# Gate weights loaded in half-column pieces, and the last chunk reordered so the final projection is split into two halves overlapped with the tail

A Trainium2 kernel in raw Bass, reviewed for correctness before it was run.

## The reference

~~~python
import numpy as np
import jax
import jax.numpy as jnp
def _softmax(x, axis=-1):
    return jax.nn.softmax(x, axis=axis)
def _gelu(x):
    return jax.nn.gelu(x, approximate=True)
def _silu(x):
    return jax.nn.silu(x)
def _sigmoid(x):
    return jax.nn.sigmoid(x)
def _layernorm(x, axis=-1, eps=1e-05):
    m = jnp.mean(x, axis=axis, keepdims=True)
    v = jnp.var(x, axis=axis, keepdims=True)
    return (x - m) / jnp.sqrt(v + eps)
def _scatter_add(tgt, idx, src, axis=0):
    return tgt.at[idx].add(src)
def _segment_sum(src, seg, n):
    return jax.ops.segment_sum(src, seg, n)
kernel_name = 'mk_recurrent_d1_jaxref_r2_0768df'
def setup_inputs(seed: int=0):
    np.random.seed(seed)
    _w = jnp.asarray
    def _L0_attn_setup():
        import jax, jax.numpy as jnp
        import numpy as np
        B, T, D, R = (8, 1024, 1024, 4)
        key = jax.random.key(seed)
        ks = jax.random.split(key, 9)
        u = jax.random.normal(ks[0], (B, T, D), dtype=jnp.float32)
        a = 3.0 + 0.2 * jax.random.uniform(ks[1], (D,), dtype=jnp.float32)
        b = 0.02 * jax.random.normal(ks[2], (D,), dtype=jnp.float32)
        c = 0.02 * jax.random.normal(ks[3], (D,), dtype=jnp.float32)
        d = 0.02 * jax.random.normal(ks[4], (D,), dtype=jnp.float32)
        gate_w = jax.random.normal(ks[5], (D, D), dtype=jnp.float32) / np.float32(np.sqrt(D))
        gate_b = jnp.zeros((D,), dtype=jnp.float32)
        d_lr_u = 0.02 * jax.random.normal(ks[6], (D, R), dtype=jnp.float32)
        d_lr_v = 0.02 * jax.random.normal(ks[7], (R, D), dtype=jnp.float32)
        return {'u': u, 'a': a, 'b': b, 'c': c, 'd': d, 'gate_w': gate_w, 'gate_b': gate_b, 'd_lr_u': d_lr_u, 'd_lr_v': d_lr_v}
    _L0_attn_in = _L0_attn_setup()
    def _L0_ffn_setup():
        import jax, jax.numpy as jnp
        import numpy as np
        TOP_K = 2
        key = jax.random.key(seed)
        ks = jax.random.split(key, 5)
        B, S, D, INTER, E = (4, 1024, 1024, 1024, 8)
        x = jax.random.normal(ks[0], (B, S, D), dtype=jnp.float32)
        w1 = jax.random.normal(ks[1], (INTER, D), dtype=jnp.float32) * (1.0 / np.sqrt(D))
        w3 = jax.random.normal(ks[2], (INTER, INTER), dtype=jnp.float32) * (1.0 / np.sqrt(INTER))
        w2 = jax.random.normal(ks[3], (D, INTER), dtype=jnp.float32) * (1.0 / np.sqrt(INTER))
        wr = jax.random.normal(ks[4], (E, D), dtype=jnp.float32) * (1.0 / np.sqrt(D))
        return {'x': x, 'w1': w1, 'w3': w3, 'w2': w2, 'wr': wr}
    _L0_ffn_in = _L0_ffn_setup()
    _d = {'L0_attn_u': _L0_attn_in['u'], 'L0_attn_a': _L0_attn_in['a'], 'L0_attn_b': _L0_attn_in['b'], 'L0_attn_c': _L0_attn_in['c'], 'L0_attn_d': _L0_attn_in['d'], 'L0_attn_gate_w': _L0_attn_in['gate_w'], 'L0_attn_gate_b': _L0_attn_in['gate_b'], 'L0_attn_d_lr_u': _L0_attn_in['d_lr_u'], 'L0_attn_d_lr_v': _L0_attn_in['d_lr_v'], 'L0_ffn_w1': _L0_ffn_in['w1'], 'L0_ffn_w3': _L0_ffn_in['w3'], 'L0_ffn_w2': _L0_ffn_in['w2'], 'L0_ffn_wr': _L0_ffn_in['wr']}
    _x0 = _d['L0_attn_u']
    _d['L0_attn_u'] = jax.random.normal(jax.random.fold_in(jax.random.key(seed), 1), (4, 1024, 1024), dtype=_x0.dtype)
    del _x0
    return _d
def reference(L0_attn_u, L0_attn_a, L0_attn_b, L0_attn_c, L0_attn_d, L0_attn_gate_w, L0_attn_gate_b, L0_attn_d_lr_u, L0_attn_d_lr_v, L0_ffn_w1, L0_ffn_w3, L0_ffn_w2, L0_ffn_wr):
    def _L0_attn_ref(u, a, b, c, d, gate_w, gate_b, d_lr_u, d_lr_v):
        import jax, jax.numpy as jnp
        import numpy as np
        B, T, D, R = (8, 1024, 1024, 4)
        Bs, Ts, Ds = u.shape
        rank = d_lr_u.shape[1]
        g = jax.nn.sigmoid(jnp.einsum('btd,ed->bte', u, gate_w) + gate_b)
        u_g = u * g
        aa = jnp.tanh(a)
        u_mean = jnp.mean(u_g, axis=1, keepdims=True)
        d_lr = u_mean @ d_lr_u @ d_lr_v / max(1.0, float(rank))
        d_eff = d + d_lr
        G = jnp.cumprod(jnp.broadcast_to(aa, (Ts, Ds)), axis=0)
        bu = b * u_g
        G_safe = G.at[0].set(jnp.maximum(G[0], 1e-06))
        z = bu / G_safe
        s = G * jnp.cumsum(z, axis=1)
        y = c * s + d_eff * u_g
        return y
    def _L0_ffn_ref(x, w1, w3, w2, wr):
        import jax, jax.numpy as jnp
        import numpy as np
        TOP_K = 2
        B, S, D = x.shape
        xr = x.reshape(-1, D)
        route_probs = jax.nn.softmax(xr @ wr.T, axis=-1)
        routes_k, indices_k = jax.lax.top_k(route_probs, TOP_K)
        gates = routes_k / jnp.sum(routes_k, axis=-1, keepdims=True)
        h = jax.nn.silu(xr @ w1.T)
        h = jax.nn.silu(h @ w3.T)
        h = h @ w2.T
        out = jnp.zeros_like(xr)
        for k in range(TOP_K):
            out = out.at[indices_k[:, k]].add(gates[:, k:k + 1] * h)
        return out.reshape(B, S, D)
    x = L0_attn_u
    xn = _layernorm(x, axis=-1)
    s = _L0_attn_ref(xn, L0_attn_a, L0_attn_b, L0_attn_c, L0_attn_d, L0_attn_gate_w, L0_attn_gate_b, L0_attn_d_lr_u, L0_attn_d_lr_v)
    g = _silu(_L0_ffn_ref(xn, L0_ffn_w1, L0_ffn_w3, L0_ffn_w2, L0_ffn_wr))
    x = x + s * g
    return x
_drawn_inputs = setup_inputs
def setup_inputs(seed=0):
    import zlib
    import numpy as np
    out = dict(_drawn_inputs(seed))
    spreads = {'L0_attn_gate_b': (0.0, 0.8)}
    factors = {'L0_attn_a': 8.0,
     'L0_attn_b': 8.0,
     'L0_attn_c': 8.0,
     'L0_attn_gate_w': 4.385,
     'L0_attn_d_lr_u': 8.0,
     'L0_attn_d_lr_v': 8.0,
     'L0_ffn_w1': 7.842,
     'L0_ffn_w3': 2.955,
     'L0_ffn_wr': 8.0}
    for name, (base, spread) in spreads.items():
        noise = np.random.default_rng([zlib.crc32(name.encode()), seed]).standard_normal(out[name].shape)
        drawn = base * np.exp(spread * noise) if base else spread * noise
        out[name] = jnp.asarray(drawn.astype(out[name].dtype))
    for name, factor in factors.items():
        out[name] = (out[name] * factor).astype(out[name].dtype)
    return out
~~~

## The kernel before

This version passed the check below.

~~~python
from contextlib import ExitStack
import concourse.bass as bass
from concourse import mybir
P = 128
D = 1024
KT = D // P
TOK = 4096
SEQ = 1024
CH = 512
NCH = TOK // CH
TPC = CH // P
E = 8
RANK = 4
EPS = 1e-5
SLOTS = 3
F32 = mybir.dt.float32
F32R = mybir.dt.float32r
U32 = mybir.dt.uint32
ALU = mybir.AluOpType
ACT = mybir.ActivationFunctionType
AX = mybir.AxisListType
CA, CB, CC, CD, CG, CU, CV, CW, CN = 0, 8, 16, 24, 32, 40, 72, 104, 168
class Waiter:
    def __init__(self, eng):
        self.eng = eng
        self.seen = {}
    def __call__(self, sem, value):
        if value > self.seen.get(id(sem), 0):
            self.seen[id(sem)] = value
            self.eng.wait_ge(sem, value)
def plan():
    visits = []
    for t in range(TPC):
        visits.append((t, "X", False))
    for t in range(TPC, 2 * TPC):
        visits.append((t, "H", False))
    for t in range(TPC, TOK // P):
        visits.append((t, "X", True))
    weights = [(m, k) for m in ("g", "w1", "w3", "w2") for k in range(KT)]
    groups, steps = [], []
    second = []
    def mm(*g):
        groups.append(g)
        steps.append(("MM", len(groups) - 1))
        if g[0] == "L2":
            second.append(len(groups) - 1)
    def s(*a):
        steps.append(a)
    s("XA", 0)
    for v in range(TPC):
        if v + 1 < TPC:
            s("XA", v + 1)
        s("XB", v)
        s("XT", v)
    for k in range(KT):
        s("W", k)
    for e in range(KT):
        if e == 0:
            s("XA", TPC)
        if e % 2 == 0:
            s("XB", TPC + e // 2)
            if e < 6:
                s("XA", TPC + e // 2 + 1)
        mm("G", 0, e)
        if e % 2 == 0:
            s("XT", TPC + e // 2)
        else:
            s("W", KT + e // 2)
    for e in range(KT):
        mm("G", 1, e)
        if e % 2 == 0:
            s("W", KT + 4 + e // 2)
    for c in range(NCH):
        nxt = 2 * TPC + c * TPC
        for f in range(KT):
            if f == KT - 1 and c + 1 < NCH:
                s("XA", nxt)
            mm("L1", c, f)
            if c == 0:
                s("W", 2 * KT + f)
                if f < 4:
                    s(f"AT{f}", 0)
            if f == 0 and c > 0:
                s("PH", 8 * c - 1)
            if f == 4:
                s("LG", c)
            if f == 5:
                s("RA", c)
            if f == 6:
                s("RB", c)
        for j in range(TPC):
            if c + 1 < NCH:
                s("XB", nxt + j)
                if j + 1 < TPC:
                    s("XA", nxt + j + 1)
            for h in range(2):
                mm("L2", c, j, h)
                if j + h > 0:
                    s("PH", 8 * c + 2 * j + h - 1)
                if h == 0 and c + 1 < NCH:
                    s("XT", nxt + j)
                if c + 1 == NCH:
                    s("W", 3 * KT + 2 * j + h)
                    if j == 2:
                        s("Y8", h)
    s("PH", 8 * NCH - 1)
    s("FIN", 0)
    return visits, weights, groups, second, steps
def program(nc, x, gwT, w1T, w3T, w2T, small, out):
    visits, weights, groups, second, steps = plan()
    gat = {g: n for n, g in enumerate(groups)}
    items = [(s[0], s[1]) for s in steps if s[0] in ("XA", "W")]
    ring_of = {it: n for n, it in enumerate(items)}
    w_dram = {"g": gwT, "w1": w1T, "w3": w3T, "w2": w2T}
    t_need = [2 * TPC] + [2 * TPC * (c + 2) for c in range(1, NCH)]
    with ExitStack() as ctx:
        def sb(name, shape, dt=F32):
            return ctx.enter_context(nc.sbuf_tensor(name, shape, dt))
        def sem(name):
            return ctx.enter_context(nc.semaphore(name))
        W1h, W1l = sb("W1h", [P, KT, D], F32R), sb("W1l", [P, KT, D], F32R)
        W3h, W3l = sb("W3h", [P, KT, D], F32R), sb("W3l", [P, KT, D], F32R)
        Xh, Xl = sb("Xh", [P, KT, CH], F32R), sb("Xl", [P, KT, CH], F32R)
        Hh, Hl = sb("Hh", [P, KT, CH], F32R), sb("Hl", [P, KT, CH], F32R)
        ring = sb("ring", [P, SLOTS, D])
        xn = sb("xn", [P, D])
        tmp = sb("tmp", [P, 2, CH])
        h2h, h2l = sb("h2h", [P, CH], F32R), sb("h2l", [P, CH], F32R)
        lg16 = sb("lg16", [16, CH])
        cst = sb("cst", [P, CN])
        ident = sb("ident", [P, P])
        ones = sb("ones", [P, P])
        two = sb("two", [16, E])
        iota = sb("iota", [P, E])
        wrr = sb("wrr", [P, KT, 2 * E], F32R)
        st = sb("st", [P, 2, 12])
        mv = sb("mv", [P, 2, 2])
        ve = sb("ve", [P, 2])
        rs = sb("rs", [P, 2])
        mhalf = sb("mhalf", [P, 1])
        L = sb("L", [P, TPC, E])
        m8 = sb("m8", [P, TPC, E])
        ix = sb("ix", [P, TPC, E], U32)
        ixf = sb("ixf", [P, TPC, 2])
        dl = sb("dl", [P, TPC])
        th = sb("th", [P, TPC])
        g12 = sb("g12", [P, 2, TPC])
        Pa = sb("Pa", [P, TPC, E])
        Pb = sb("Pb", [P, TPC, E])
        Pr = sb("Pr", [P, TPC, 2 * E], F32R)
        hb = sb("hb", [P, KT])
        aa = sb("aa", [P, KT])
        us = sb("us", [P, 2, KT])
        um = sb("um", [P, KT])
        pr = sb("pr", [P, KT, RANK])
        prs = sb("prs", [P, RANK])
        rr = sb("rr", [P, RANK])
        de = sb("de", [P, KT])
        ug8 = sb("ug8", [P, KT, E])
        Gt = sb("Gt", [P, KT, E])
        Gi = sb("Gi", [P, KT, E])
        y = sb("y", [P, KT, E])
        oh, ol = (h[:, 0:KT * E].rearrange("p (k e) -> p k e", e=E) for h in (h2h, h2l))
        main = [ctx.enter_context(nc.psum_tensor(f"main{i}", [P, CH], F32)) for i in range(3)]
        tb = [ctx.enter_context(nc.psum_tensor(f"tb{i}", [P, CH], F32)) for i in range(2)]
        lgp = ctx.enter_context(nc.psum_tensor("lgp", [P, CH], F32))
        acc = [ctx.enter_context(nc.psum_tensor(f"acc{i}", [P, CH], F32)) for i in range(2)]
        s_ld = [sem(f"s_ld{i}") for i in range(SLOTS)]
        s_st = [sem(f"s_st{i}") for i in range(SLOTS)]
        s_cp = sem("s_cp")
        s_cst = sem("s_cst")
        s_id = sem("s_id")
        s_po = sem("s_po")
        s_hb = sem("s_hb")
        s_wrh = sem("s_wrh")
        s_wr = sem("s_wr")
        s_dv = sem("s_dv")
        s_mv = sem("s_mv")
        s_rs = sem("s_rs")
        s_xn = sem("s_xn")
        s_T = sem("s_T")
        s_thi = sem("s_thi")
        s_tlo = sem("s_tlo")
        s_whi = sem("s_whi")
        s_wlo = sem("s_wlo")
        s_mm = sem("s_mm")
        s_ev = sem("s_ev")
        s_lo = sem("s_lo")
        s_ph = sem("s_ph")
        s_lg = sem("s_lg")
        s_lge = sem("s_lge")
        s_lgt = sem("s_lgt")
        s_lgc = sem("s_lgc")
        s_dl = sem("s_dl")
        s_th = sem("s_th")
        s_p = sem("s_p")
        s_um = sem("s_um")
        s_ra = sem("s_ra")
        s_att = sem("s_att")
        s_y = sem("s_y")
        s_yt = sem("s_yt")
        s_ye = sem("s_ye")
        s_x8 = sem("s_x8")
        s_f = sem("s_f")
        s_fa = sem("s_fa")
        s_fv = sem("s_fv")
        s_out = sem("s_out")
        NI, NV, NW = len(items), len(visits), len(weights)
        slot_of = [n % SLOTS for n in range(NI)]
        x8_slot, a16_slot, fin_slot = [(NI + i) % SLOTS for i in range(3)]
        a16 = ring[0:16, a16_slot, :]
        x8 = ring[0:E, x8_slot, :]
        fin = ring[0:E, fin_slot, :]
        y8 = xn[0:E, :]
        def loaded(wait, it):
            n = ring_of[it]
            wait(s_ld[n % SLOTS], 16 * (n // SLOTS + 1))
        def dest(v):
            t, where, _ = visits[v]
            hi, lo = (Xh, Xl) if where == "X" else (Hh, Hl)
            return hi, lo, (t % TPC) * P
        def w_dst(w):
            m, k = weights[w]
            hi, lo = (W1h, W1l) if m in ("w1", "w2") else (W3h, W3l)
            return hi[:, k, :], lo[:, k, :]
        def gate_x(c):
            return (Xh, Xl) if c == 0 else (Hh, Hl)
        block = ctx.enter_context(nc.Block())
        @block.sync
        def _(eng):
            wait = Waiter(eng)
            stored = [0] * SLOTS
            def store(n):
                kind, i = items[n]
                if kind != "XA" or not visits[i][2]:
                    return
                t = visits[i][0]
                loaded(wait, items[n])
                eng.dma_start(out[t * P:(t + 1) * P, :], ring[:, slot_of[n], :]).then_inc(s_st[slot_of[n]], 16)
                stored[slot_of[n]] += 16
            def free(n):
                if n < SLOTS:
                    return
                kind, i = items[n - SLOTS] if n - SLOTS < NI else (None, 0)
                if kind == "XA":
                    wait(s_xn, i + 1)
                    if stored[n % SLOTS]:
                        wait(s_st[n % SLOTS], stored[n % SLOTS])
                elif kind == "W":
                    wait(s_wlo, i + 1)
            for n in range(NI):
                free(n)
                kind, i = items[n]
                if kind == "XA":
                    t = visits[i][0]
                    src = x[t * P:(t + 1) * P, :]
                else:
                    m, k = weights[i]
                    src = w_dram[m][k * P:(k + 1) * P, :]
                eng.dma_start(ring[:, slot_of[n], :], src).then_inc(s_ld[slot_of[n]], 16)
                if n >= 1:
                    store(n - 1)
                if (kind, i) == ("W", 2 * KT - 1):
                    eng.dma_start(out[E:CH, :], x[E:CH, :]).then_inc(s_cp, 16)
            store(NI - 1)
            free(NI)
            eng.dma_start(x8, x[0:E, :]).then_inc(s_x8, 16)
            for h in range(2):
                wait(s_f, 2 + h)
                eng.dma_start(out[0:E, h * CH:(h + 1) * CH], fin[:, h * CH:(h + 1) * CH]).then_inc(s_out, 16)
            wait(s_cp, 16)
            for q in range(SLOTS):
                wait(s_st[q], stored[q])
            wait(s_out, 32)
        @block.gpsimd
        def _(eng):
            wait = Waiter(eng)
            eng.memset(ident[:, :], 0.0).then_inc(s_po, 1)
            eng.memset(ones[:, :], 1.0).then_inc(s_id, 1)
            eng.memset(two[:, :], 0.0).then_inc(s_po, 1)
            eng.memset(mhalf[:, :], -0.5).then_inc(s_po, 1)
            wait(s_po, 2)
            eng.affine_select(out=ident[:, :], in_=ident[:, :], compare_op=ALU.not_equal, fill=1.0,
                              base=0, pattern=[[-1, P]], channel_multiplier=1).then_inc(s_id, 1)
            eng.affine_select(out=two[:, :], in_=two[:, :], compare_op=ALU.not_equal, fill=1.0,
                              base=0, pattern=[[-1, E]], channel_multiplier=1).then_inc(s_po, 1)
            wait(s_po, 4)
            eng.affine_select(out=two[:, :], in_=two[:, :], compare_op=ALU.not_equal, fill=1.0,
                              base=-E, pattern=[[-1, E]], channel_multiplier=1).then_inc(s_id, 1)
            eng.iota(iota[:, :], pattern=[[1, E]], base=0, channel_multiplier=0,
                     allow_small_or_imprecise_dtypes=True).then_inc(s_id, 1)
            n = 4
            for v in range(NV):
                b = v % 2
                wait(s_mv, v + 1)
                eng.tensor_scalar(ve[:, b:b + 1], mv[:, b, 1:2], EPS, None, ALU.add).then_inc(s_po, 1)
                n += 1
                wait(s_po, n)
                eng.tensor_tensor(rs[:, b:b + 1], ve[:, b:b + 1], mhalf[:, :], ALU.pow).then_inc(s_rs, 1)
        @block.scalar
        def _(eng):
            wait = Waiter(eng)
            eng.dma_start(cst[:, :], small).then_inc(s_cst, 16)
            wait(s_cst, 16)
            eng.activation(hb[:, :], cst[:, CG:CG + KT], ACT.Copy, scale=0.5).then_inc(s_hb, 1)
            eng.activation(aa[:, :], cst[:, CA:CA + KT], ACT.Tanh).then_inc(s_hb, 1)
            eng.activation(wrr[:, :, 0:E], cst[:, CW:CW + KT * E].rearrange("p (k e) -> p k e", e=E),
                           ACT.Copy).then_inc(s_wrh, 1)
            for kind, i in steps:
                if kind == "W":
                    m, k = weights[i]
                    loaded(wait, (kind, i))
                    if m == "w3":
                        wait(s_mm, gat[("G", 1, KT - 1)] + 1)
                    if m == "w2":
                        wait(s_mm, gat[("L1", NCH - 1, KT - 1)] + 1)
                    eng.activation(w_dst(i)[0], ring[:, slot_of[ring_of[(kind, i)]], :], ACT.Copy).then_inc(s_whi, 1)
                elif kind == "XT":
                    hi, lo, t0 = dest(i)
                    for h in range(2):
                        wait(s_T, 2 * i + h + 1)
                        eng.activation(hi[:, 4 * h:4 * h + 4, t0:t0 + P],
                                       tb[h][:, :].rearrange("p (k t) -> p k t", t=P), ACT.Copy).then_inc(s_thi, 1)
                elif kind == "MM":
                    g = groups[i]
                    wait(s_mm, i + 1)
                    if i >= 2:
                        wait(s_lo, i - 1)
                    ps = main[i % 3][:, :]
                    if g[0] == "G":
                        e = g[2]
                        wait(s_hb, 1)
                        eng.activation(tmp[:, i % 2, :], ps, ACT.Tanh, bias=hb[:, e:e + 1], scale=0.5).then_inc(s_ev, 1)
                        continue
                    eng.activation(tmp[:, i % 2, :], ps, ACT.Silu)
                    if g[0] == "L1":
                        hi = Hh[:, g[2], :]
                    else:
                        hi = h2h[:, :]
                        wait(s_ph, second.index(i))
                    eng.activation(hi, ps, ACT.Silu).then_inc(s_ev, 1)
                elif kind == "LG":
                    wait(s_lg, i + 1)
                    eng.activation(lg16[:, :], lgp[0:16, :], ACT.Copy).then_inc(s_lge, 1)
                elif kind == "RB":
                    wait(s_dl, i + 1)
                    eng.activation(th[:, :], dl[:, :], ACT.Tanh, scale=0.5).then_inc(s_th, 1)
                elif kind == "Y8":
                    wait(s_yt, i + 1)
                    eng.activation(y8[:, i * CH:(i + 1) * CH], lgp[0:E, :], ACT.Copy).then_inc(s_ye, 1)
                elif kind == "FIN":
                    wait(s_ph, 8 * NCH)
                    wait(s_wlo, NW)
                    eng.activation(a16[:, 0:CH], acc[0][0:16, :], ACT.Copy).then_inc(s_fa, 1)
                    wait(s_f, 1)
                    eng.activation(oh, lgp[:, 0:KT * E].rearrange("p (k e) -> p k e", e=E),
                                   ACT.Copy).then_inc(s_fa, 1)
                    for h in range(2):
                        wait(s_mm, len(groups) + h + 1)
                        eng.activation(tmp[0:E, h, :], main[h][0:E, :], ACT.Silu).then_inc(s_fa, 1)
        @block.tensor
        def _(eng):
            wait = Waiter(eng)
            wait(s_id, 4)
            def three(ps, sh, sl, mh, ml, first, last):
                eng.matmul(ps, sh, mh, start=first, stop=False)
                eng.matmul(ps, sh, ml, start=False, stop=False)
                return eng.matmul(ps, sl, mh, start=False, stop=last)
            for kind, i in steps:
                if kind == "XT":
                    wait(s_xn, i + 1)
                    for h in range(2):
                        if i >= 1:
                            wait(s_tlo, 2 * i + h - 1)
                        for q in range(4):
                            k = 4 * h + q
                            mm = eng.transpose(tb[h][:, q * P:(q + 1) * P], xn[:, k * P:(k + 1) * P], ident[:, :])
                        mm.then_inc(s_T, 1)
                elif kind == "MM":
                    g = groups[i]
                    ps = main[i % 3][:, :]
                    if i >= 3:
                        wait(s_ev, i - 2)
                    if g[0] == "G":
                        wait(s_tlo, 2 * TPC * (g[1] + 1))
                    elif g[0] == "L1":
                        wait(s_tlo, t_need[g[1]])
                    for k in range(KT):
                        first, last = k == 0, k == KT - 1
                        if g[0] == "G":
                            mh, ml = gate_x(g[1])
                            e = g[2]
                            wait(s_wlo, k + 1)
                            mm = three(ps, W3h[:, k, e * P:(e + 1) * P], W3l[:, k, e * P:(e + 1) * P],
                                       mh[:, k, :], ml[:, k, :], first, last)
                        elif g[0] == "L1":
                            f = g[2]
                            wait(s_wlo, KT + k + 1)
                            mm = three(ps, W1h[:, k, f * P:(f + 1) * P], W1l[:, k, f * P:(f + 1) * P],
                                       Xh[:, k, :], Xl[:, k, :], first, last)
                        else:
                            c, j, h = g[1:]
                            wait(s_wlo, 2 * KT + k + 1)
                            wait(s_lo, gat[("L1", c, k)] + 1)
                            mm = three(ps, Hh[:, k, j * P:(j + 1) * P], Hl[:, k, j * P:(j + 1) * P],
                                       W3h[:, k, h * CH:(h + 1) * CH], W3l[:, k, h * CH:(h + 1) * CH], first, last)
                    mm.then_inc(s_mm, 1)
                elif kind == "PH":
                    c, j, h = groups[second[i]][1:]
                    wait(s_p, c + 1)
                    wait(s_lo, second[i] + 1)
                    eng.matmul(acc[h][0:16, :], Pr[:, j, :], h2h[:, :], start=(i < 2), stop=False)
                    eng.matmul(acc[h][0:16, :], Pr[:, j, :], h2l[:, :], start=False,
                               stop=(i >= 8 * NCH - 2)).then_inc(s_ph, 1)
                elif kind == "AT1":
                    wait(s_um, 1)
                    eng.matmul(lgp[:, 0:RANK], ones[:, :], prs[:, :], start=True, stop=True).then_inc(s_ra, 1)
                elif kind == "LG":
                    wait(s_wr, 1)
                    wait(s_att, 1)
                    if i >= 1:
                        wait(s_lgc, i)
                    for k in range(KT):
                        eng.matmul(lgp[0:16, :], wrr[:, k, :], Xh[:, k, :], start=(k == 0), stop=False)
                        mm = eng.matmul(lgp[0:16, :], wrr[:, k, :], Xl[:, k, :], start=False, stop=(k == KT - 1))
                    mm.then_inc(s_lg, 1)
                elif kind == "RA":
                    wait(s_lge, i + 1)
                    for j in range(TPC):
                        mm = eng.matmul(lgp[:, j * E:(j + 1) * E], lg16[:, j * P:(j + 1) * P], two[:, :],
                                        start=True, stop=True)
                    mm.then_inc(s_lgt, 1)
                elif kind == "Y8":
                    wait(s_y, 1)
                    wait(s_lgc, NCH)
                    if i:
                        wait(s_ye, i)
                    for q in range(4):
                        mm = eng.matmul(lgp[0:E, q * P:(q + 1) * P], y[:, 4 * i + q, :], ident[:, :],
                                        start=True, stop=True)
                    mm.then_inc(s_yt, 1)
                elif kind == "FIN":
                    wait(s_fa, 1)
                    wait(s_fv, 1)
                    wait(s_ye, 2)
                    for k in range(KT):
                        mm = eng.matmul(lgp[:, k * E:(k + 1) * E], a16[:, k * P:(k + 1) * P], two[:, :],
                                        start=True, stop=True)
                    mm.then_inc(s_f, 1)
                    wait(s_ev, len(groups))
                    wait(s_fa, 2)
                    wait(s_wlo, NW)
                    for h in range(2):
                        ps = main[h][0:E, :]
                        cols = slice(h * CH, (h + 1) * CH)
                        for k in range(KT):
                            eng.matmul(ps, oh[:, k, :], W1h[:, k, cols], start=(k == 0), stop=False)
                            eng.matmul(ps, oh[:, k, :], W1l[:, k, cols], start=False, stop=False)
                        wait(s_fv, 2)
                        for k in range(KT):
                            mm = eng.matmul(ps, ol[:, k, :], W1h[:, k, cols], start=False, stop=(k == KT - 1))
                        mm.then_inc(s_mm, 1)
        @block.vector
        def _(eng):
            wait = Waiter(eng)
            count = [0]
            def link(ins):
                count[0] += 1
                ins.then_inc(s_dv, 1)
                wait(s_dv, count[0])
            def tt(o, a, b, op):
                return eng.tensor_tensor(o, a, b, op)
            wait(s_wrh, 1)
            tt(wrr[:, :, E:2 * E], cst[:, CW:CW + KT * E].rearrange("p (k e) -> p k e", e=E),
               wrr[:, :, 0:E].bitcast(F32), ALU.subtract).then_inc(s_wr, 1)
            def attention():
                wait(s_ra, 1)
                link(eng.tensor_copy(rr[:, :], lgp[:, 0:RANK]))
                dv = cst[:, CV:CV + KT * RANK].rearrange("p (k r) -> p k r", r=RANK)
                link(tt(pr[:, :, :], dv, rr[:, :].unsqueeze(1).to_broadcast([P, KT, RANK]), ALU.mult))
                link(eng.tensor_reduce(de[:, :], pr[:, :, :], AX.X, ALU.add))
                link(eng.scalar_tensor_tensor(de[:, :], de[:, :], 1.0 / max(1.0, float(RANK)), cst[:, CD:CD + KT],
                                              ALU.mult, ALU.add))
                wait(s_hb, 2)
                link(eng.tensor_copy(Gt[:, :, 0], aa[:, :]))
                for t in range(1, E):
                    link(tt(Gt[:, :, t], Gt[:, :, t - 1], aa[:, :], ALU.mult))
                link(eng.tensor_copy(Gi[:, :, :], Gt[:, :, :]))
                link(eng.tensor_scalar(Gi[:, :, 0], Gt[:, :, 0], 1e-6, None, ALU.max))
                link(eng.reciprocal(Gi[:, :, :], Gi[:, :, :]))
                def col(c0):
                    return cst[:, c0:c0 + KT].unsqueeze(2).to_broadcast([P, KT, E])
                link(tt(y[:, :, :], ug8[:, :, :], col(CB), ALU.mult))
                link(tt(y[:, :, :], y[:, :, :], Gi[:, :, :], ALU.mult))
                for t in range(1, E):
                    link(tt(y[:, :, t], y[:, :, t], y[:, :, t - 1], ALU.add))
                link(tt(y[:, :, :], y[:, :, :], Gt[:, :, :], ALU.mult))
                link(tt(y[:, :, :], y[:, :, :], col(CC), ALU.mult))
                link(tt(ug8[:, :, :], ug8[:, :, :], de[:, :].unsqueeze(2).to_broadcast([P, KT, E]), ALU.mult))
                tt(y[:, :, :], y[:, :, :], ug8[:, :, :], ALU.add).then_inc(s_y, 1)
            for kind, i in steps:
                if kind == "XA":
                    b = i % 2
                    src = ring[:, slot_of[ring_of[(kind, i)]], :]
                    loaded(wait, (kind, i))
                    eng.bn_stats(st[:, b, 0:6], src[:, 0:CH])
                    link(eng.bn_stats(st[:, b, 6:12], src[:, CH:D]))
                    eng.bn_aggr(mv[:, b, :], st[:, b, :]).then_inc(s_mv, 1)
                elif kind == "XB":
                    b = i % 2
                    wait(s_rs, i + 1)
                    if i:
                        wait(s_T, 2 * i)
                    eng.tensor_scalar(xn[:, :], ring[:, slot_of[ring_of[("XA", i)]], :], mv[:, b, 0:1], rs[:, b:b + 1],
                                      ALU.subtract, ALU.mult).then_inc(s_xn, 1)
                elif kind == "XT":
                    hi, lo, t0 = dest(i)
                    for h in range(2):
                        wait(s_thi, 2 * i + h + 1)
                        tt(lo[:, 4 * h:4 * h + 4, t0:t0 + P], tb[h][:, :].rearrange("p (k t) -> p k t", t=P),
                           hi[:, 4 * h:4 * h + 4, t0:t0 + P].bitcast(F32), ALU.subtract).then_inc(s_tlo, 1)
                elif kind == "W":
                    wait(s_whi, i + 1)
                    hi, lo = w_dst(i)
                    tt(lo, ring[:, slot_of[ring_of[(kind, i)]], :], hi.bitcast(F32), ALU.subtract).then_inc(s_wlo, 1)
                elif kind == "MM":
                    g = groups[i]
                    if g[0] == "G":
                        c, e = g[1:]
                        hi, lo = gate_x(c)
                        wait(s_tlo, 2 * TPC * (c + 1))
                        link(tt(lgp[:, :], hi[:, e, :].bitcast(F32), lo[:, e, :].bitcast(F32), ALU.add))
                        wait(s_ev, i + 1)
                        ins = eng.scalar_tensor_tensor(lgp[:, :], tmp[:, i % 2, :], 1.0, lgp[:, :], ALU.add, ALU.mult,
                                                       accum_out=us[:, c, e:e + 1])
                        ins.then_inc(s_lo, 1)
                        wait(s_lo, i + 1)
                        if c == 0:
                            link(eng.tensor_scalar(ug8[:, e, :], lgp[:, 0:E], 0.5, None, ALU.mult))
                        continue
                    wait(s_ev, i + 1)
                    hi, lo = (Hh[:, g[2], :], Hl[:, g[2], :]) if g[0] == "L1" else (h2h[:, :], h2l[:, :])
                    tt(lo, tmp[:, i % 2, :], hi.bitcast(F32), ALU.subtract).then_inc(s_lo, 1)
                elif kind == "AT0":
                    link(tt(um[:, :], us[:, 0, :], us[:, 1, :], ALU.add))
                    link(eng.tensor_scalar(um[:, :], um[:, :], 0.5 / SEQ, None, ALU.mult))
                    du = cst[:, CU:CU + KT * RANK].rearrange("p (k r) -> p k r", r=RANK)
                    link(tt(pr[:, :, :], du, um[:, :].unsqueeze(2).to_broadcast([P, KT, RANK]), ALU.mult))
                    eng.tensor_reduce(prs[:, :], pr[:, :, :].rearrange("p k r -> p r k"), AX.X, ALU.add).then_inc(s_um, 1)
                elif kind == "AT2":
                    attention()
                    tt(um[:, :], um[:, :], um[:, :], ALU.mult).then_inc(s_att, 1)
                elif kind == "RA":
                    wait(s_lgt, i + 1)
                    eng.tensor_copy(L[:, :, :], lgp[:, 0:TPC * E].rearrange("p (j e) -> p j e", e=E)).then_inc(s_lgc, 1)
                    wait(s_lgc, i + 1)
                    for j in range(TPC):
                        ins = eng.max(m8[:, j, :], L[:, j, :])
                    link(ins)
                    for j in range(TPC):
                        eng.max_index(ix[:, j, :], m8[:, j, :], L[:, j, :])
                    tt(dl[:, :], m8[:, :, 0], m8[:, :, 1], ALU.subtract).then_inc(s_dl, 1)
                    wait(s_dl, i + 1)
                    link(eng.tensor_copy(ixf[:, :, :], ix[:, :, 0:2]))
                elif kind == "RB":
                    wait(s_th, i + 1)
                    eng.tensor_scalar(g12[:, 0, :], th[:, :], 0.5, 0.5, ALU.mult, ALU.add)
                    link(eng.tensor_scalar(g12[:, 1, :], th[:, :], -0.5, 0.5, ALU.mult, ALU.add))
                    for j in range(TPC):
                        for r, o in ((0, Pa), (1, Pb)):
                            ins = eng.tensor_scalar(o[:, j, :], iota[:, :], ixf[:, j, r:r + 1], g12[:, r, j:j + 1],
                                                    ALU.is_equal, ALU.mult)
                    link(ins)
                    link(tt(Pa[:, :, :], Pa[:, :, :], Pb[:, :, :], ALU.add))
                    link(eng.tensor_copy(Pr[:, :, 0:E], Pa[:, :, :]))
                    tt(Pr[:, :, E:2 * E], Pa[:, :, :], Pr[:, :, 0:E].bitcast(F32), ALU.subtract).then_inc(s_p, 1)
                elif kind == "FIN":
                    wait(s_ph, 8 * NCH)
                    eng.tensor_copy(a16[:, CH:D], acc[1][0:16, :]).then_inc(s_fv, 1)
                    wait(s_fa, 2)
                    tt(ol, lgp[:, 0:KT * E].rearrange("p (k e) -> p k e", e=E), oh.bitcast(F32),
                       ALU.subtract).then_inc(s_fv, 1)
                    wait(s_x8, 16)
                    for h in range(2):
                        cols = slice(h * CH, (h + 1) * CH)
                        wait(s_fa, 3 + h)
                        link(tt(fin[:, cols], tmp[0:E, h, :], y8[:, cols], ALU.mult))
                        tt(fin[:, cols], fin[:, cols], x8[:, cols], ALU.add).then_inc(s_f, 1)
def kernel(**inputs):
    import numpy as np
    import concourse.bacc as bacc
    from concourse.bass_utils import run_bass_kernel_spmd
    nc = bacc.Bacc("TRN2", target_bir_lowering=False, num_devices=1, dynamic_dma_scratch_size=1024)
    t = {k: np.asarray(v) for k, v in inputs.items()}
    def rows(v):
        return np.ascontiguousarray(v.reshape(KT, P, -1).transpose(1, 0, 2).reshape(P, -1))
    small = np.concatenate(
        [rows(t["L0_attn_" + n]) for n in ("a", "b", "c", "d", "gate_b", "d_lr_u")]
        + [rows(t["L0_attn_d_lr_v"].T), rows(t["L0_ffn_wr"].T)], axis=1)
    arrays = {
        "x": np.ascontiguousarray(t["L0_attn_u"].reshape(TOK, D)),
        "gwT": np.ascontiguousarray(t["L0_attn_gate_w"].T),
        "w1T": np.ascontiguousarray(t["L0_ffn_w1"].T),
        "w3T": np.ascontiguousarray(t["L0_ffn_w3"].T),
        "w2T": np.ascontiguousarray(t["L0_ffn_w2"].T),
        "small": np.ascontiguousarray(small),
    }
    args = [nc.dram_tensor(n, a.shape, mybir.dt.from_np(a.dtype), kind="ExternalInput").ap() for n, a in arrays.items()]
    out = nc.dram_tensor("out", (TOK, D), F32, kind="ExternalOutput").ap()
    program(nc, *args, out)
    r = run_bass_kernel_spmd(nc, [arrays], core_ids=[0])
    return r.results[0]["out"].reshape(t["L0_attn_u"].shape)
~~~

## The change

The first gate matmuls should start once half of the gate weight has arrived, so that weight is loaded as eight pieces of two k-tiles by 512 columns, left column half first. In the last chunk the second-layer groups run all row tiles of column half 0 before half 1, so `acc[0]` closes four groups early. Its transpose (`FT 0`) then runs under the remaining work, and the first half of the final w2 contraction (`FM 0`), `PH 63`, `FT 1` and `FM 1` stay on the tail. The transposed operand moves from `h2h`/`h2l` into `wrr`, so its first half does not have to wait for the last `PH`, and `lg16` replaces the ring slot as staging.

~~~diff
--- before.py
+++ after.py
@@ -35,9 +35,10 @@
     for t in range(TPC, 2 * TPC):
         visits.append((t, "H", False))
     for t in range(TPC, TOK // P):
         visits.append((t, "X", True))
-    weights = [(m, k) for m in ("g", "w1", "w3", "w2") for k in range(KT)]
+    weights = [("g", q, h) for h in range(2) for q in range(KT // 2)]
+    weights += [(m, k, 0) for m in ("w1", "w3", "w2") for k in range(KT)]
     groups, steps = [], []
     second = []
     def mm(*g):
         groups.append(g)
@@ -51,26 +52,25 @@
         if v + 1 < TPC:
             s("XA", v + 1)
         s("XB", v)
         s("XT", v)
-    for k in range(KT):
-        s("W", k)
+    for w in range(KT // 2):
+        s("W", w)
     for e in range(KT):
-        if e == 0:
+        if e < KT // 2:
+            s("W", KT // 2 + e)
+        if e == 2:
             s("XA", TPC)
-        if e % 2 == 0:
-            s("XB", TPC + e // 2)
+        if 3 <= e < 7:
+            s("XB", TPC + e - 3)
             if e < 6:
-                s("XA", TPC + e // 2 + 1)
+                s("XA", TPC + e - 2)
         mm("G", 0, e)
-        if e % 2 == 0:
-            s("XT", TPC + e // 2)
-        else:
-            s("W", KT + e // 2)
+        if 3 <= e < 7:
+            s("XT", TPC + e - 3)
     for e in range(KT):
+        s("W", KT + e)
         mm("G", 1, e)
-        if e % 2 == 0:
-            s("W", KT + 4 + e // 2)
     for c in range(NCH):
         nxt = 2 * TPC + c * TPC
         for f in range(KT):
             if f == KT - 1 and c + 1 < NCH:
@@ -87,25 +87,33 @@
             if f == 5:
                 s("RA", c)
             if f == 6:
                 s("RB", c)
-        for j in range(TPC):
-            if c + 1 < NCH:
+        if c + 1 < NCH:
+            for j in range(TPC):
                 s("XB", nxt + j)
                 if j + 1 < TPC:
                     s("XA", nxt + j + 1)
-            for h in range(2):
-                mm("L2", c, j, h)
-                if j + h > 0:
-                    s("PH", 8 * c + 2 * j + h - 1)
-                if h == 0 and c + 1 < NCH:
-                    s("XT", nxt + j)
-                if c + 1 == NCH:
-                    s("W", 3 * KT + 2 * j + h)
-                    if j == 2:
-                        s("Y8", h)
+                for h in range(2):
+                    mm("L2", c, j, h)
+                    if j + h > 0:
+                        s("PH", 8 * c + 2 * j + h - 1)
+                    if h == 0:
+                        s("XT", nxt + j)
+            continue
+        for n in range(2 * TPC):
+            mm("L2", c, n % TPC, n // TPC)
+            s("W", 3 * KT + n)
+            if n > 0:
+                s("PH", 8 * c + n - 1)
+            if n in (2, 3):
+                s("Y8", n - 2)
+            if n == TPC + 1:
+                s("FT", 0)
+    s("FM", 0)
     s("PH", 8 * NCH - 1)
-    s("FIN", 0)
+    s("FT", 1)
+    s("FM", 1)
     return visits, weights, groups, second, steps
 def program(nc, x, gwT, w1T, w3T, w2T, small, out):
     visits, weights, groups, second, steps = plan()
     gat = {g: n for n, g in enumerate(groups)}
@@ -159,9 +167,9 @@
         ug8 = sb("ug8", [P, KT, E])
         Gt = sb("Gt", [P, KT, E])
         Gi = sb("Gi", [P, KT, E])
         y = sb("y", [P, KT, E])
-        oh, ol = (h[:, 0:KT * E].rearrange("p (k e) -> p k e", e=E) for h in (h2h, h2l))
+        oh, ol = wrr[:, :, 0:E], wrr[:, :, E:2 * E]
         main = [ctx.enter_context(nc.psum_tensor(f"main{i}", [P, CH], F32)) for i in range(3)]
         tb = [ctx.enter_context(nc.psum_tensor(f"tb{i}", [P, CH], F32)) for i in range(2)]
         lgp = ctx.enter_context(nc.psum_tensor("lgp", [P, CH], F32))
         acc = [ctx.enter_context(nc.psum_tensor(f"acc{i}", [P, CH], F32)) for i in range(2)]
@@ -206,24 +214,37 @@
         s_fv = sem("s_fv")
         s_out = sem("s_out")
         NI, NV, NW = len(items), len(visits), len(weights)
         slot_of = [n % SLOTS for n in range(NI)]
-        x8_slot, a16_slot, fin_slot = [(NI + i) % SLOTS for i in range(3)]
-        a16 = ring[0:16, a16_slot, :]
+        x8_slot, fin_slot = NI % SLOTS, (NI + 1) % SLOTS
         x8 = ring[0:E, x8_slot, :]
         fin = ring[0:E, fin_slot, :]
         y8 = xn[0:E, :]
+        fps = [main[(len(groups) + 1 + h) % 3] for h in range(2)]
+        def lgo(i):
+            return lgp[:, 4 * i * E:4 * (i + 1) * E].rearrange("p (k e) -> p k e", e=E)
         def loaded(wait, it):
             n = ring_of[it]
             wait(s_ld[n % SLOTS], 16 * (n // SLOTS + 1))
         def dest(v):
             t, where, _ = visits[v]
             hi, lo = (Xh, Xl) if where == "X" else (Hh, Hl)
             return hi, lo, (t % TPC) * P
+        def w_cut(w):
+            m, k, h = weights[w]
+            if m == "g":
+                return slice(2 * k, 2 * k + 2), slice(h * CH, (h + 1) * CH)
+            return slice(k, k + 1), slice(0, D)
+        def w_src(w):
+            ks, cs = w_cut(w)
+            return w_dram[weights[w][0]].rearrange("(k p) n -> p k n", p=P)[:, ks, cs]
+        def w_ring(w):
+            ks, _ = w_cut(w)
+            return ring[:, slot_of[ring_of[("W", w)]], :].rearrange("p (k n) -> p k n", k=ks.stop - ks.start)
         def w_dst(w):
-            m, k = weights[w]
-            hi, lo = (W1h, W1l) if m in ("w1", "w2") else (W3h, W3l)
-            return hi[:, k, :], lo[:, k, :]
+            ks, cs = w_cut(w)
+            hi, lo = (W1h, W1l) if weights[w][0] in ("w1", "w2") else (W3h, W3l)
+            return hi[:, ks, cs], lo[:, ks, cs]
         def gate_x(c):
             return (Xh, Xl) if c == 0 else (Hh, Hl)
         block = ctx.enter_context(nc.Block())
         @block.sync
@@ -252,22 +273,21 @@
                 free(n)
                 kind, i = items[n]
                 if kind == "XA":
                     t = visits[i][0]
-                    src = x[t * P:(t + 1) * P, :]
+                    dst, src = ring[:, slot_of[n], :], x[t * P:(t + 1) * P, :]
                 else:
-                    m, k = weights[i]
-                    src = w_dram[m][k * P:(k + 1) * P, :]
-                eng.dma_start(ring[:, slot_of[n], :], src).then_inc(s_ld[slot_of[n]], 16)
+                    dst, src = w_ring(i), w_src(i)
+                eng.dma_start(dst, src).then_inc(s_ld[slot_of[n]], 16)
                 if n >= 1:
                     store(n - 1)
                 if (kind, i) == ("W", 2 * KT - 1):
                     eng.dma_start(out[E:CH, :], x[E:CH, :]).then_inc(s_cp, 16)
             store(NI - 1)
             free(NI)
             eng.dma_start(x8, x[0:E, :]).then_inc(s_x8, 16)
             for h in range(2):
-                wait(s_f, 2 + h)
+                wait(s_f, 3 + h)
                 eng.dma_start(out[0:E, h * CH:(h + 1) * CH], fin[:, h * CH:(h + 1) * CH]).then_inc(s_out, 16)
             wait(s_cp, 16)
             for q in range(SLOTS):
                 wait(s_st[q], stored[q])
@@ -307,15 +327,15 @@
             eng.activation(wrr[:, :, 0:E], cst[:, CW:CW + KT * E].rearrange("p (k e) -> p k e", e=E),
                            ACT.Copy).then_inc(s_wrh, 1)
             for kind, i in steps:
                 if kind == "W":
-                    m, k = weights[i]
+                    m = weights[i][0]
                     loaded(wait, (kind, i))
                     if m == "w3":
                         wait(s_mm, gat[("G", 1, KT - 1)] + 1)
                     if m == "w2":
                         wait(s_mm, gat[("L1", NCH - 1, KT - 1)] + 1)
-                    eng.activation(w_dst(i)[0], ring[:, slot_of[ring_of[(kind, i)]], :], ACT.Copy).then_inc(s_whi, 1)
+                    eng.activation(w_dst(i)[0], w_ring(i), ACT.Copy).then_inc(s_whi, 1)
                 elif kind == "XT":
                     hi, lo, t0 = dest(i)
                     for h in range(2):
                         wait(s_T, 2 * i + h + 1)
@@ -347,18 +367,15 @@
                     eng.activation(th[:, :], dl[:, :], ACT.Tanh, scale=0.5).then_inc(s_th, 1)
                 elif kind == "Y8":
                     wait(s_yt, i + 1)
                     eng.activation(y8[:, i * CH:(i + 1) * CH], lgp[0:E, :], ACT.Copy).then_inc(s_ye, 1)
-                elif kind == "FIN":
-                    wait(s_ph, 8 * NCH)
-                    wait(s_wlo, NW)
-                    eng.activation(a16[:, 0:CH], acc[0][0:16, :], ACT.Copy).then_inc(s_fa, 1)
-                    wait(s_f, 1)
-                    eng.activation(oh, lgp[:, 0:KT * E].rearrange("p (k e) -> p k e", e=E),
-                                   ACT.Copy).then_inc(s_fa, 1)
+                elif kind == "FT":
+                    wait(s_f, i + 1)
+                    eng.activation(oh[:, 4 * i:4 * i + 4, :], lgo(i), ACT.Copy).then_inc(s_fa, 1)
+                elif kind == "FM" and i == 1:
                     for h in range(2):
                         wait(s_mm, len(groups) + h + 1)
-                        eng.activation(tmp[0:E, h, :], main[h][0:E, :], ACT.Silu).then_inc(s_fa, 1)
+                        eng.activation(tmp[0:E, h, :], fps[h][0:E, :], ACT.Silu).then_inc(s_fa, 1)
         @block.tensor
         def _(eng):
             wait = Waiter(eng)
             wait(s_id, 4)
@@ -389,9 +406,9 @@
                         first, last = k == 0, k == KT - 1
                         if g[0] == "G":
                             mh, ml = gate_x(g[1])
                             e = g[2]
-                            wait(s_wlo, k + 1)
+                            wait(s_wlo, (e // (KT // 2)) * (KT // 2) + k // 2 + 1)
                             mm = three(ps, W3h[:, k, e * P:(e + 1) * P], W3l[:, k, e * P:(e + 1) * P],
                                        mh[:, k, :], ml[:, k, :], first, last)
                         elif g[0] == "L1":
                             f = g[2]
@@ -408,11 +425,11 @@
                 elif kind == "PH":
                     c, j, h = groups[second[i]][1:]
                     wait(s_p, c + 1)
                     wait(s_lo, second[i] + 1)
-                    eng.matmul(acc[h][0:16, :], Pr[:, j, :], h2h[:, :], start=(i < 2), stop=False)
+                    eng.matmul(acc[h][0:16, :], Pr[:, j, :], h2h[:, :], start=(c + j == 0), stop=False)
                     eng.matmul(acc[h][0:16, :], Pr[:, j, :], h2l[:, :], start=False,
-                               stop=(i >= 8 * NCH - 2)).then_inc(s_ph, 1)
+                               stop=(c == NCH - 1 and j == TPC - 1)).then_inc(s_ph, 1)
                 elif kind == "AT1":
                     wait(s_um, 1)
                     eng.matmul(lgp[:, 0:RANK], ones[:, :], prs[:, :], start=True, stop=True).then_inc(s_ra, 1)
                 elif kind == "LG":
@@ -438,29 +455,26 @@
                     for q in range(4):
                         mm = eng.matmul(lgp[0:E, q * P:(q + 1) * P], y[:, 4 * i + q, :], ident[:, :],
                                         start=True, stop=True)
                     mm.then_inc(s_yt, 1)
-                elif kind == "FIN":
-                    wait(s_fa, 1)
-                    wait(s_fv, 1)
+                elif kind == "FT":
+                    wait(s_fv, 2 * i + 1)
                     wait(s_ye, 2)
-                    for k in range(KT):
-                        mm = eng.matmul(lgp[:, k * E:(k + 1) * E], a16[:, k * P:(k + 1) * P], two[:, :],
+                    for k in range(4 * i, 4 * i + 4):
+                        mm = eng.matmul(lgp[:, k * E:(k + 1) * E], lg16[:, (k % 4) * P:(k % 4 + 1) * P], two[:, :],
                                         start=True, stop=True)
                     mm.then_inc(s_f, 1)
-                    wait(s_ev, len(groups))
-                    wait(s_fa, 2)
+                elif kind == "FM":
+                    wait(s_ev, len(groups) - 1)
                     wait(s_wlo, NW)
+                    wait(s_fv, 2 * i + 2)
                     for h in range(2):
-                        ps = main[h][0:E, :]
                         cols = slice(h * CH, (h + 1) * CH)
-                        for k in range(KT):
-                            eng.matmul(ps, oh[:, k, :], W1h[:, k, cols], start=(k == 0), stop=False)
-                            eng.matmul(ps, oh[:, k, :], W1l[:, k, cols], start=False, stop=False)
-                        wait(s_fv, 2)
-                        for k in range(KT):
-                            mm = eng.matmul(ps, ol[:, k, :], W1h[:, k, cols], start=False, stop=(k == KT - 1))
-                        mm.then_inc(s_mm, 1)
+                        for k in range(4 * i, 4 * i + 4):
+                            mm = three(fps[h][0:E, :], oh[:, k, :], ol[:, k, :], W1h[:, k, cols], W1l[:, k, cols],
+                                       k == 0, k == KT - 1)
+                        if i == 1:
+                            mm.then_inc(s_mm, 1)
         @block.vector
         def _(eng):
             wait = Waiter(eng)
             count = [0]
@@ -521,9 +535,9 @@
                            hi[:, 4 * h:4 * h + 4, t0:t0 + P].bitcast(F32), ALU.subtract).then_inc(s_tlo, 1)
                 elif kind == "W":
                     wait(s_whi, i + 1)
                     hi, lo = w_dst(i)
-                    tt(lo, ring[:, slot_of[ring_of[(kind, i)]], :], hi.bitcast(F32), ALU.subtract).then_inc(s_wlo, 1)
+                    tt(lo, w_ring(i), hi.bitcast(F32), ALU.subtract).then_inc(s_wlo, 1)
                 elif kind == "MM":
                     g = groups[i]
                     if g[0] == "G":
                         c, e = g[1:]
@@ -573,14 +587,15 @@
                     link(ins)
                     link(tt(Pa[:, :, :], Pa[:, :, :], Pb[:, :, :], ALU.add))
                     link(eng.tensor_copy(Pr[:, :, 0:E], Pa[:, :, :]))
                     tt(Pr[:, :, E:2 * E], Pa[:, :, :], Pr[:, :, 0:E].bitcast(F32), ALU.subtract).then_inc(s_p, 1)
-                elif kind == "FIN":
-                    wait(s_ph, 8 * NCH)
-                    eng.tensor_copy(a16[:, CH:D], acc[1][0:16, :]).then_inc(s_fv, 1)
-                    wait(s_fa, 2)
-                    tt(ol, lgp[:, 0:KT * E].rearrange("p (k e) -> p k e", e=E), oh.bitcast(F32),
+                elif kind == "FT":
+                    wait(s_ph, 8 * NCH - (TPC if i == 0 else 0))
+                    eng.tensor_copy(lg16[:, :], acc[i][0:16, :]).then_inc(s_fv, 1)
+                    wait(s_fa, i + 1)
+                    tt(ol[:, 4 * i:4 * i + 4, :], lgo(i), oh[:, 4 * i:4 * i + 4, :].bitcast(F32),
                        ALU.subtract).then_inc(s_fv, 1)
+                elif kind == "FM" and i == 1:
                     wait(s_x8, 16)
                     for h in range(2):
                         cols = slice(h * CH, (h + 1) * CH)
                         wait(s_fa, 3 + h)
~~~

## The check

The check is the build for the chip, then a run in the instruction-level simulator with its race detector on. The run must end, and the outputs must be finite and agree with the reference within bounds. The ways it can end:

A. it passes
B. a data race: two accesses to the same memory (SBUF, PSUM or DRAM) that nothing orders, a PSUM bank conflict among them
C. a semaphore race: a wait that different increments can meet, or an increment or clear that is not ordered with a wait and can change what the wait sees
D. deadlock or hang: instructions wait on each other for ever, whether the build finds the cycle, the simulator stops, or the run times out
E. NaN or inf turns up in an output or on the way
F. wrong values: finite, but they differ from the reference by more than the check allows
G. a read of memory that was never written or still holds another tile's data, or an access out of bounds
H. the build refuses the kernel: no space, an operand or instruction that the hardware rules do not allow, or a check of the builder such as low-precision accumulation
I. the chip stops the program with an error

## The review, before the run

**Main banks in the tail (least trusted).** There are 16 + 64 + 64 = 144 groups. `fps = [main[(len(groups) + 1 + h) % 3] ...]` therefore gives `main[1]` and `main[2]`, the banks of groups 142 and 143. `FM` waits only `wait(s_ev, len(groups) - 1)` = 143, which covers group 142 but not group 143 in `main[2]`.

What closes the gap is `wait(s_wlo, NW)`. `W 31` follows `mm` 143 in the steps. Vector therefore passes `wait(s_ev, i + 1)` = 144 before the subtract that brings `s_wlo` to 32. ACT's reads of `main[2]` thus precede `FM 0`. The order is indirect but real.

**Accumulation across FM 0 and FM 1.** Only `PH 63` (`acc[1]`) and `FT 1` (`lgp`) run on PE between them, so `main[1]` and `main[2]` stay untouched. By the Trainium skill's "PSUM — Partial Sum Buffer", a start clears bits only over its own bank and quadrants. `k == 0` starts and `k == KT - 1` stops each bank once.

**acc.** In the last chunk `PH 56..59` are h=0, j=0..3. `FT 0` waits `8 * NCH - TPC` = 60, so `acc[0]` is complete while PE writes `acc[1]`, another bank. `start=(c + j == 0)` fires once per bank, and the stop fires at j=3 of chunk 7 for each.

**lg16.** The last `RA` reads precede Vector's copy through `s_lgt` = 8. `FT 1` rewrites it after Vector waited `s_fa` 1, which follows `s_f` 1 from PE's reads.

**wrr as oh/ol.** The last `LG` is at f=4 of chunk 7, and ACT waited `s_lg` = 8. `FT 1` writes k 4..7, and its `s_f` = 2 comes after `FM 0`'s reads on PE. Both halves keep dtype F32R.

**lgp.** `Y8` finishes (`s_ye` 2) before `FT 0`. `FT 1` waits `s_fv` 3, which includes the `ol` read of `FT 0`. ACT and Vector reads are serialized by `s_fa`.

**Counts.**
- `s_fv` reaches 1,2 then 3,4; PE waits 1, 2, 3, 4.
- `s_fa` reaches 1, 2 in FT and 3, 4 in FM.
- `s_f` is 1, 2 from PE and 3, 4 from Vector; sync waits 3, 4. Vector's increments depend on both of PE's, so the mix is ordered.
- `s_mm` ends at 146; ACT waits 145, 146.

**Deadlock, tail.** ACT's evacuation of 143 needs `s_ph` 63, and PE issues `PH 62` before `FM 0`. `s_wlo` 32 needs no `PH 63`. `FT 0` on PE waits for Vector, which needs group 141 evacuated, which needs `s_ph` 61. `PH 60` precedes `FT 0`, so this resolves.

**Ring.** Item order equals step order. Between `XA 4` and `XB 4` lies only `W 7`; between `XA 8` and `XB 8` only `W 23`. Three slots suffice. There are 68 items: `x8` takes slot 2, freed by `W 29` (`s_wlo` 30). `fin` takes slot 0, last held by `W 30`, which Vector has already read.

**Gate pieces.** The index is 4h+q. The wait `(e // (KT // 2)) * (KT // 2) + k // 2 + 1` gives 1..4 for e<4 and 5..8 after. Source, ring view and destination are all [128, 2, 512], or [128, 1, 1024] otherwise. `W 7` stands before group 3, ahead of group 4 that needs it. ACT writes columns 512..1023 while PE reads columns 0..511 of the same k-tile. The bytes are disjoint although the strided spans interleave; only a detector using bounding ranges would object.

**H visits.** `XT 4..7` end at e=6, and `G 1` waits `s_tlo` 16. `tb` and `xn` reuse waits are unchanged.

**Other.** `y8` in `xn` is written after the last transposes (`s_T` 72). `tmp` reuse in `FM` follows `s_mm` 145, after Vector's last reads. SBUF size is unchanged. FT writes all 64 `lgp` columns before they are read. Numerics differ only in summation order.

Chances: A 87, B 5, C 1, D 2, E 0.5, F 2, G 0.5, H 1.5, I 0.5.
Forecast: A

## The result

The version passed the check.

## Why

The pass fits a trace in which every moved hand-over still has a wait behind it. Only one run of this version is shown, and no version with a line left out, so every slip named here is not run.

**Banks of the final product.** There are 16 + 64 + 64 = 144 groups, so `fps` is `main[1]` and `main[2]`, last used by groups 142 and 143. `wait(s_ev, len(groups) - 1)` covers group 142 only. Group 143 is covered by `wait(s_wlo, NW)`. `s("W", 3 * KT + n)` stands after its `mm`, so Vector waits for `s_ev` 144 before the subtract that raises `s_wlo` to 32. With the last `W` step ahead of its `mm`, `s_wlo` 32 would no longer imply group 143's evacuation. `FM 0` could then write `main[2]` while ScalarE reads it.

**The tail cycle.** TensorE issues `PH 62`, then `FM 0`. ScalarE's second Silu of group 143 waits for `s_ph` 63, which `PH 62` supplies, and `s_wlo` 32 lies behind that Silu. With `FM 0` ahead of `PH 62`, TensorE would wait for `s_wlo` 32 while ScalarE waited for a `PH 62` that TensorE had not reached: a deadlock.

**`FT 0`.** In the last chunk `PH 56..59` are the four h = 0 groups. `wait(s_ph, 8 * NCH - (TPC if i == 0 else 0))` is 60, so `acc[0]` is complete, and later `PH` steps write `acc[1]`, another bank. TensorE reaches `FT 0` after `PH 60`, so both that count and the `s_ph` 61 needed by group 141 are already issued. At n = 3 in the loop, TensorE would stop at `FT 0` before `PH 59`, which Vector needs.

**Staging.** `lg16` was last read by chunk 7's `RA`, and Vector waited for `s_lgt` 8. Vector rewrites it in `FT 1` only after `s_fa` 1, which follows TensorE's reads through `s_f` 1. `oh` and `ol` in `wrr` are written after the last `LG`, since ScalarE waited for `s_lg` 8. `FT 1` writes k 4..7, while `FM 0` reads k 0..3.

**Counts.** `s_f` now gets 1 and 2 from TensorE and 3 and 4 from Vector, and sync uses `wait(s_f, 3 + h)`. With the old `2 + h`, `FT 1` would have met the first wait, so `fin` could have been sent out while its slot still held weight data. `s_fv` runs 1 to 4 against waits `2 * i + 1` and `2 * i + 2`. `s_mm` ends at 146.

**Accumulation.** `k == 0` starts each bank in `FM 0`, and `k == KT - 1` stops it in `FM 1`. Between them TensorE runs only `PH 63` and `FT 1`, in `acc[1]` and `lgp`. The Trainium skill's page "PSUM — Partial Sum Buffer" limits the clear by a start to its own bank and the quadrants written, so the partial sums survive.

**Gate pieces.** Piece (h, q) has index 4h + q. `(e // (KT // 2)) * (KT // 2) + k // 2 + 1` asks for 1..4 while e < 4 and 5..8 after. Waiting only on `k // 2 + 1` would leave groups 4..7 to an indirect cover: TensorE passes `XT 4` before group 4, and the `s_xn` 5 it waits for is raised by `XB 4`, which stands after `W 7` on Vector. ScalarE may fill columns 512..1023 while TensorE reads columns 0..511; the pass shows that the detector accepted those interleaved but disjoint accesses.

The pass does not show which waits have slack, nor whether the new order is faster.

## On a chip

The moved hand-overs rest on semaphores in the code and on the order of each engine's own instructions, so a chip's different timing should not reorder them, but no chip run is shown. The page "PSUM — Partial Sum Buffer" says that two engines in one bank and quadrant at the same time raise an error and can corrupt data; by the trace above the tail keeps them apart. The rounding of the F32R products on silicon and the gain in time rest on nothing shown.

## The review in hindsight

The review was right, and the deciding step was its first. It saw that `wait(s_ev, len(groups) - 1)` reaches 143 and leaves group 143 in `main[2]` uncovered. It then found the cover in `wait(s_wlo, NW)`, because "`W 31` follows `mm` 143 in the steps". Stopping at the first half could have led to a forecast of a data race.

It also closed the two tail cycles with numbers: `PH 62` before `FM 0`, and `PH 60` before `FT 0`. It counted `s_f`, whose increments come from two engines.

It left one question open, whether a detector using bounding ranges would object to the split gate writes. The code alone could not answer that; the pass did.

## What to carry to other kernels

When the tail of a kernel is split so that part of it overlaps earlier work, recompute which PSUM banks it takes over and follow each wait to the last reader of that bank. The cover may come through another semaphore, and then it depends on the order of the steps. For each step moved forward on one engine, check that the steps still behind it on that engine are not needed by its own waits. When a semaphore gains an increment, recount every wait on it, and where its increments come from two engines check what orders them.
